# A change to a kernel

A Trainium2 kernel in raw Bass for eight cores. Each change is traced through the code before it is run; then its result is given, and at the end why.

## The inputs

From the reference program:

~~~python
kernel_name = 'mk_conv_preact_d2_conv_nhwc192_r2_f5de6b'
~~~

The reference program's inputs, by name, type and shape, before any split over the cores:

~~~text
x: float32 [16, 32, 32, 96]
L0_conv_Wq: float32 [96, 8, 32]
L0_conv_bq: float32 [8, 32]
L0_conv_Wk: float32 [98, 8, 32]
L0_conv_bk: float32 [8, 32]
L0_conv_Wv: float32 [98, 8, 32]
L0_conv_bv: float32 [8, 32]
L0_conv_Wo: float32 [8, 32, 96]
L0_conv_bo: float32 [96]
L1_conv_A: float32 [96, 96]
L1_conv_Bv: float32 [96]
L1_conv_Cv: float32 [96]
L1_conv_Dv: float32 [96]
L1_conv_res_scale: float32 [1]
~~~

## The kernel

This version passes the check below. Parts that the changes do not touch are left out, as marked.

~~~python
import concourse.bass as bass
from concourse import mybir
from contextlib import ExitStack
def after(eng, semaphore, count):
    if count > 0:
        eng.wait_ge(semaphore, count)
def scan_pieces(chunks, length, groups):
    pieces, place, last = [], {}, length - 1
    def piece(name, powers, to, steps, source, source_step, *needs):
        place[name] = len(pieces)
        pieces.append((powers, to, steps, source, source_step, max([place[n] + 1 for n in needs], default=0)))
    def inside(c):
        return f"inside{next(n for n, (c0, c1) in enumerate(groups) if c0 <= c < c1)}.{last}"
    for j in range(1, length):
        for n, (c0, c1) in enumerate(groups):
            piece(f"inside{n}.{j}", [1], slice(c0, c1), slice(j, j + 1), slice(c0, c1), j - 1, *([f"inside{n}.{j - 1}"] if j > 1 else []))
    for c in range(1, chunks):
        piece(f"end{c}", list(range(1, length + 1)), slice(c, c + 1), slice(0, length), slice(c - 1, c), last,
              inside(0) if c == 1 else f"end{c - 1}", inside(c))
    return pieces
def paired_pieces(chunks, length, groups):
    pieces, place, last = [], {}, length - 1
    ends = slice(last, length)
    def piece(name, power, to, steps, source, source_step, *needs):
        place[name] = len(pieces)
        pieces.append(([power], to, steps, source, source_step, max([place[n] + 1 for n in needs], default=0)))
    def pairs(c0, c1, *needs):
        piece(f"pairs{c0}", length, slice(c0 + 1, c1, 2), ends, slice(c0, c1 - 1, 2), last, *needs)
    def end(c, back, *needs):
        piece(f"end{c}", back * length, slice(c, c + 1), ends, slice(c - back, c - back + 1), last, *needs)
    def rest(c0, c1, power, *needs):
        piece(f"rest{c0}.{power}", power, slice(c0, c1), slice(power - 1, power), slice(c0 - 1, c1 - 1), last, *needs)
    for j in range(1, length):
        for n, (c0, c1) in enumerate(groups):
            piece(f"inside{n}.{j}", 1, slice(c0, c1), slice(j, j + 1), slice(c0, c1), j - 1, *([f"inside{n}.{j - 1}"] if j > 1 else []))
    inside = [f"inside{n}.{last}" for n in range(len(groups))]
    pairs(0, 4, inside[0], inside[1])
    pairs(4, 8, inside[1], inside[2])
    end(3, 2, "pairs0")
    end(2, 1, "pairs0")
    rest(1, 3, 1, "pairs0")
    rest(1, 3, 2, "pairs0")
    end(5, 2, "end3", "pairs4")
    end(4, 1, "end3")
    rest(1, 3, 3, "pairs0")
    rest(3, 5, 1, "end2")
    end(6, 1, "end5")
    end(7, 2, "end5")
    rest(3, 5, 2, "end2")
    rest(3, 5, 3, "end2")
    for power in range(1, length):
        rest(5, 8, power, "end6")
    assert (chunks, groups) == (8, [(0, 2), (2, 5), (5, 8)])
    return pieces
def pieces_through(pieces, chunk):
    return max(n for n, p in enumerate(pieces) if p[1].start <= chunk < p[1].stop) + 1
def conv_attention_scan(nc, ins, out, shape, heads, depth, groups):
    B, H, W, C = shape
    f32 = mybir.dt.float32
    ALU, ACT, AX = mybir.AluOpType, mybir.ActivationFunctionType, mybir.AxisListType
    P = 128
    N_TOK = H * W
    HP, WP = H + 2, W + 2
    BR, BC = 4, 8
    KR, KC = BR + 2, BC + 2
    NB, NQ, NK, KPAD = W // BC, BR * BC, KR * KC, 64
    STRIPS = H // BR
    SLOTS = B * STRIPS
    HG = heads // 2
    QC = NB * NQ
    CA = C + 3
    NSEQ = H + W + 2
    CHUNK = 4
    CHUNKS = H // CHUNK
    HALF = H // 2
    MEMBERS = C // groups
    NJ = N_TOK // P
    K_ROWS = [[(0, 6), (6, 8), (14, 10), (24, 10)], [(0, 10), (10, 12), (22, 12)]]
    VALUE_BUFS = 3
    V_ROWS, V_PAIRS = [(0, 12), (12, 24), (24, HP)], NB // 2
    V_KEYS = KC * max(r1 - r0 for r0, r1 in V_ROWS)
    WIN_SLOTS = [-1, 1, 3, 7, 8, 10]
    V_SLOTS = [0, 0, 1, 2, 4, 5, 7, 8, 9, 10, 11, 12]
    EPS, SCALE = 1e-5, float(depth) ** -0.5
    PADS = 2
# ... lines 86 to 89 left out
    PLACES = ("early", "mid", "late", "end")
    XT_JOBS = [4, 2]
    JOBS = {(-1, n): job for n, job in enumerate([("XT", 0, u) for u in range(XT_JOBS[0])] + [("G1", 0), ("K", 0, 0, 0), ("K", 0, 0, 1)])}
# ... lines 93 to 97 left out
    ORDER = sorted(JOBS, key=lambda at: (at[0], PLACES.index(at[1]) if at[0] >= 0 else at[1]))
    def drained_by_act(job):
        return job[0] == "XT" or (job[0] == "K" and job[3] == 0)
    def done_at(job):
        return [JOBS[at] for at in ORDER].index(job) + 1
    def drains_to(job):
        return sum(drained_by_act(JOBS[at]) == drained_by_act(job) for at in ORDER[:done_at(job)])
    ctx = ExitStack()
    with ctx:
        def sb(name, dims, dt=f32):
            return ctx.enter_context(nc.sbuf_tensor(name, dims, dt))
        def pb(name, banks=1):
            return ctx.enter_context(nc.psum_tensor(name, [P, 512 * banks], f32))
        def sem(name):
            return ctx.enter_context(nc.semaphore(name))
# ... lines 113 to 126 left out
        powers = sb("powers", [C, 8, C])
        made_vecs = sb("made_vecs", [C, 2])
        A1, T1, A2, T2, A3, A4, T4, A8 = range(8)
        POWER = {1: A1, 2: A2, 3: A3, 4: A4, 8: A8}
# ... lines 131 to 142 left out
        DS = depth + 1
# ... lines 144 to 156 left out
        blank = sb("blank", [P, P])
# ... lines 158 to 162 left out
        state = sb("state", [C, 2, CHUNKS, CHUNK, NSEQ])
# ... lines 164 to 172 left out
        pt_ps, op_ps, qt_ps, scan_ps, v_ps, job_ps = (pb(n) for n in ("pt_ps", "op_ps", "qt_ps", "scan_ps", "v_ps", "job_ps"))
        SCAN_BANKS = [[scan_ps], [v_ps, score_banks[0], qt_ps, score_banks[1]]]
        OUT_BANKS = [[job_ps, pt_ps], [op_ps, scan_ps]]
        LAST = SLOTS - 1
        def halves(s):
            return (0, 1) if s == LAST else (None,)
        def count(s, g):
            return s + 1 + (g or 0)
        def heads_of(g):
            return slice(0, heads) if g is None else slice(HG * g, HG * g + HG)
        def pairs_of(g):
            return range(HG) if g is None else range(HG // 2 * g, HG // 2 * (g + 1))
        def scores_of(g):
            banks = score_ps[:, :].rearrange("p (r h k) -> p r h k", r=2, k=KPAD)[:, :, 0:HG, 0:NK]
            return banks if g is None else banks[:, g:g + 1]
        def by_bank(ap, g):
            n = 2 if g is None else 1
            return ap.rearrange("p (r h) k -> p r h k", r=n)
        def pt_bank(g):
            return job_ps if g == 1 else pt_ps
        def o_bank(g):
            return op_ps if g is None else score_banks[g]
        def ot_bank(g):
            return qt_ps[:, 2 * QC:4 * QC] if g is None else pt_bank(g)
        def proj_bank(s):
            return v_ps[0:C, 0:QC] if s in (LAST - 2, LAST) else op_ps[0:C, 3 * QC:4 * QC]
        NORM_ROWS = [[(0, BR + 1), (BR + 1, 3 * BR + 1), (3 * BR + 1, H)], [(0, 2 * BR + 1), (2 * BR + 1, H)]]
        def parts_to(i, row):
            return (len(NORM_ROWS[0]) if i else 0) + next(n + 1 for n, (_, r1) in enumerate(NORM_ROWS[i]) if min(row, H) <= r1)
        BANK_OF = {("XT", 0, 1): score_banks[0], ("XT", 0, 2): score_banks[1], ("XT", 0, 3): qt_ps, ("G1", 0): v_ps, ("K", 0, 0, 1): pt_ps, ("K", 0, 1, 1): scan_ps} | {("K", 1, part, 1): scan_ps for part in range(len(K_ROWS[1]))}
# ... lines 203 to 211 left out
        stats1_done, guarded1, rstd1 = (sem(n) for n in ("stats1_done", "guarded1", "rstd1"))
        stats2_done, averaged2, guarded2, rstd2 = (sem(n) for n in ("stats2_done", "averaged2", "guarded2", "rstd2"))
        members_made = sem("members_made")
        g2_done = sem("g2_done")
# ... lines 216 to 218 left out
        scan_mm = [sem("scan_mm0"), sem("scan_mm1")]
        scan_add = [sem("scan_add0"), sem("scan_add1")]
        gain_ready, line_gain_ready = sem("gain_ready"), sem("line_gain_ready")
        own_ready = [sem("own_ready0"), sem("own_ready1")]
        down_weighed = [sem("down_weighed0"), sem("down_weighed1")]
        down_pool = [sem("down_pool0"), sem("down_pool1")]
        along_weighed, down_dve = sem("along_weighed"), sem("down_dve")
        dr2 = sem("dr2")
        line_terms = [sem("line_terms0"), sem("line_terms1")]
        lines_added = [sem("lines_added0"), sem("lines_added1")]
        last_lines, y_ready = sem("last_lines"), sem("y_ready")
        out_done, out_copied = sem("out_done"), [sem("out_copied0"), sem("out_copied1")]
        tiles_done, tiles_copied = sem("tiles_done"), [sem("tiles_copied0"), sem("tiles_copied1")]
        stored = sem("stored")
        power_done, power_made = sem("power_done"), sem("power_made")
        job_done, act_drained, dve_drained = sem("job_done"), sem("act_drained"), sem("dve_drained")
        parity_made = sem("parity_made")
        x_halves, x_loaded = [sem("x_halves0"), sem("x_halves1")], sem("x_loaded")
        norm_in, mask_in, weights_in, drift_in, scan_in = (sem(n) for n in ("norm_in", "mask_in", "weights_in", "drift_in", "scan_in"))
        pos_in = [sem("pos_in0"), sem("pos_in1")]
        values_zeroed, pads_zeroed, borders_zeroed = (sem(n) for n in ("values_zeroed", "pads_zeroed", "borders_zeroed"))
        blank_zeroed = sem("blank_zeroed")
        DRIFT_IN, WO_IN, SCAN_IN = 32, 32, 32
        lines_in, wo_in, value_weights_in = (sem(n) for n in ("lines_in", "wo_in", "value_weights_in"))
        drift_done, drift_made, lines_made, fixed_made = (sem(n) for n in ("drift_done", "drift_made", "lines_made", "fixed_made"))
        dr_made = sem("dr_made")
        xp_img = [xp[:, i, :].rearrange("p (h w) -> p h w", w=WP) for i in range(2)]
        def key_part(i, part, keys):
            r0, n = K_ROWS[i][part]
            return keys.rearrange("p (r w) -> p r w", w=WP)[:, r0:r0 + n, :]
        def key_bank(i, part, bank):
            n = K_ROWS[i][part][1]
            return bank[:, 0:n * WP].rearrange("p (r w) -> p r w", w=WP)
        def value_parts(s):
            i, n = divmod(s, STRIPS)
            parts = [(len(V_ROWS) * i + g, max(r0, BR * n), min(r1, BR * n + KR)) for g, (r0, r1) in enumerate(V_ROWS)]
            return [p for p in parts if p[1] < p[2]]
        def loads_of(s):
            return 16 * sum(2 * len(value_parts(n)) for n in range(s % VALUE_BUFS, s + 1, VALUE_BUFS))
        def groups_at(slot):
            return [g for g in range(len(WIN_SLOTS)) if WIN_SLOTS[g] == slot]
        def pairs_at(slot):
            return [m for m in range(len(V_SLOTS)) if V_SLOTS[m] == slot]
        def drained(job):
            return act_drained if drained_by_act(job) else dve_drained
        def by_head(scores):
            return scores.rearrange("p (h k) -> p h k", k=KPAD)
        def pair_at(j):
            return 2 * (j % 2) + j // 2
        def columns(i, t0, t1):
            return state[:, i].rearrange("c a j n -> c (a j) n")[:, t0:t1, 0:W]
        def rows(i, t0, t1):
            return state[:, i].rearrange("c a j n -> c (a j) n")[:, t0:t1, W:W + H]
        def diagonal(i, k):
            return state[:, i].rearrange("c a j n -> c (a j) n")[:, :, W + H + k]
        DOWN_CHUNKS = [[(0, 4), (4, 8)], [(0, 2), (2, 4)]]
        LINE_CHUNKS = [(0, 4), (4, 8)]
        TILES = N_TOK // P
        def diagonals(i):
            return state[:, i].rearrange("c a j n -> c n (a j)")[:, W + H:W + H + 2]
        LINES = [slice(0, (W + 1) * (H - 1) + 1, W + 1), slice(W - 1, (W - 1) * H + 1, W - 1)]
        SCAN_GROUPS = [(0, 2), (2, 5), (5, 8)]
        PIECES = [scan_pieces(CHUNKS, CHUNK, [(0, 4), (4, 8)]), paired_pieces(CHUNKS, CHUNK, SCAN_GROUPS)]
        SCAN_FROM = SLOTS - 4
        SCAN_AT = [(SCAN_FROM, 4)] + [(SLOTS - 3, k) for k in range(1, 4)] + [(SLOTS - 2, k) for k in range(4)] + [(LAST, 2)]
        TAIL_PIECES = range(len(SCAN_AT), len(PIECES[0]))
        NORM2_SLOT = STRIPS + 2
        def pieces_at(s, k):
            return [SCAN_AT.index((s, k))] if (s, k) in SCAN_AT else []
        def scan_bank(i, p):
            _, to, steps = PIECES[i][p][:3]
            n, a = steps.stop - steps.start, len(range(to.start, to.stop, to.step or 1))
            return SCAN_BANKS[i][p % len(SCAN_BANKS[i])][0:C, 0:a * n * NSEQ].rearrange("c (a j n) -> c a j n", j=n, n=NSEQ)
        ROUNDS = [[(T1, None, A1)], [(A2, T1, A1), (T2, A1, T1)], [(A3, T1, A2), (A4, T2, A2), (T4, A2, T2)], [(A8, T4, A4)]]
        POWER_SLOT = 3
        block = ctx.enter_context(nc.Block())
        def line_part(k, c0, c1):
            first, step = LINES[k].start, LINES[k].step
            return slice(first + step * CHUNK * c0, first + step * (CHUNK * c1 - 1) + 1, step)
        def tiles_to_store(u):
            n = TILES // 2
            return y_t[1][:, n * u:n * u + n, :], by_token[:, 1, n * C * u:n * C * (u + 1)].rearrange("p (t c) -> p t c", c=C)
        def chunk_rows(c0, c1):
            return slice(W * CHUNK * c0, W * CHUNK * c1)
        def down(i, c0, c1):
            return columns(i, CHUNK * c0, CHUNK * c1)
        def along(i, c0, c1):
            return rows(i, CHUNK * c0, CHUNK * c1).rearrange("c w h -> c h w")
        def by_rows(ap):
            return ap.rearrange("c (h q j) -> c h q j", q=W // NJ, j=NJ)
        def y_half(u):
            n = NJ // 2
            return y_cm[:, :].rearrange("c j (h q) -> c h q j", q=W // NJ)[:, :, :, n * u:n * u + n]
        def half_of(ap, u):
            n = NJ // 2
            return by_rows(ap)[:, :, :, n * u:n * u + n]
        @block.sync
        def _(sp):
            half = slice(NJ // 2 * C, NJ * C)
            sp.dma_start(ident, ins["constants"][:, 0:P]).then_inc(norm_in, 16)
            sp.dma_start(by_token[:, 0, half], x_v[0][:, half]).then_inc(x_halves[1], 16)
            for r in range(2):
                sp.dma_start(wv_rows[:, P * r:P * r + P].rearrange("c (g n) -> c g n", g=2), ins["rows"][:, 0:heads * depth].rearrange("c (g r n) -> c r g n", g=2, r=2)[:, r])\
                    .then_inc(drift_in, 16)
            key_query = slice(0, 2 * heads * depth)
            sp.dma_start(weights[:, 0:2, :].rearrange("c k n -> c (k n)"), ins["weights"][:, key_query]).then_inc(weights_in, 16)
            sp.dma_start(xp[C:CA, 0, :], ins["pos_k"]).then_inc(pos_in[0], 16)
            sp.dma_start(pos, ins["rows"][:, heads * depth:]).then_inc(lines_in, 16)
            sp.dma_start(wv, ins["weights"][:, 2 * heads * depth:]).then_inc(value_weights_in, 16)
            sp.dma_start(fixed_in[:, P:], ins["constants"][:, P:]).then_inc(mask_in, 16)
            sp.dma_start(vecs[:, :], ins["vectors"]).then_inc(scan_in, 16)
            sp.dma_start(powers[:, A1, :], ins["A"]).then_inc(scan_in, 16)
            sp.wait_ge(xp_ready, 1)
            sp.dma_start(by_token[:, 1, :], x_v[1]).then_inc(x_loaded, 16)
            sp.dma_start(xp[C:CA, 1, :], ins["pos_k"]).then_inc(pos_in[1], 16)
            def load_values(s):
                after(sp, pv_done, s - VALUE_BUFS + 1)
                for g, r0, r1 in value_parts(s):
                    sp.wait_ge(v_ready, V_PAIRS * (g + 1))
                    n, first = divmod(s, STRIPS)[1], V_ROWS[g % len(V_ROWS)][0]
                    dst, src = KC * (r0 - BR * n), KC * (r0 - first)
                    for e in range(2):
                        sp.dma_start(v_sb[KPAD * e + dst:KPAD * e + dst + KC * (r1 - r0), s % VALUE_BUFS, :, e].rearrange("k b j d -> k b (j d)"),
                                     v_tok[src:src + KC * (r1 - r0), g % 2, :, e].rearrange("k b j d -> k b (j d)")).then_inc(v_loaded[s % VALUE_BUFS], 16)
            sp.wait_ge(values_zeroed, 1)
            sp.wait_ge(ones_made, 1)
            for s in range(SLOTS):
                load_values(s)
            def store(u):
                sp.wait_ge(out_copied[u], 1)
                half = slice(NJ // 2 * C * u, NJ // 2 * C * (u + 1))
                sp.dma_start(y_v[0][:, half], by_token[:, 0, half]).then_inc(stored, 16)
            store(0)
            sp.wait_ge(tiles_copied[0], 1)
            sp.dma_start(*tiles_to_store(0)).then_inc(stored, 16)
            store(1)
            sp.wait_ge(stored, 16 * 4)
        @block.tensor
        def _(pe):
            def scores(s):
                i, n = divmod(s, STRIPS)
                pe.wait_ge(q_ready, s + 1)
                after(pe, masked, s)
                needed = next(p for p, (r0, rows_) in enumerate(K_ROWS[i]) if BR * n + KR <= r0 + rows_)
                for hg in range(2):
                    pe.wait_ge(drained(("K", i, needed, hg)), drains_to(("K", i, needed, hg)))
                    for r in range(2):
                        part = slice(2 * depth * r, 2 * depth * (r + 1))
                        for b in range(NB):
                            keys = k_bd[part, i, hg].rearrange("p h (r w) -> p h r w", w=WP)
                            keys = keys[:, :, BR * n:BR * n + KR, BC * b:BC * b + KC]
                            dst = score_banks[r][NQ * b:NQ * b + NQ, 2 * KPAD * hg:2 * KPAD * (hg + 1)]
                            dst = by_head(dst)[:, :, 0:NK].rearrange("p h (r w) -> p h r w", w=KC)
                            done = nc.tensor.matmul(dst, q_sb[part, s % 2, hg, NQ * b:NQ * b + NQ], keys, start=True, stop=True)
                done.then_inc(scored, 1)
            def queries(s):
# ... lines 375 to 479 left out
            def power_round(r):
# ... lines 481 to 490 left out
                done.then_inc(power_done, 1)
            def scan_product(i, p):
                nb = len(SCAN_BANKS[i])
                terms, to, steps, source, source_step, needs = PIECES[i][p]
                over_steps = steps.stop - steps.start == len(terms)
                if p == 0:
                    pe.wait_ge(power_made, len(ROUNDS))
                    pe.wait_ge(in_pool[i], 2 - i)
                if i == 0 and p < 2:
                    pe.wait_ge(in_dve[0], p + 1)
                    pe.wait_ge(in_act[0], p + 1)
                if i == 1 and p < 3:
                    pe.wait_ge(in_dve[1], p + 2)
                    pe.wait_ge(in_act[1], p + 1)
                after(pe, scan_add[i], max(needs, p - nb + 1))
                for n, power in enumerate(terms):
                    dst = scan_bank(i, p)[:, :, n, :] if over_steps else scan_bank(i, p)[:, n:n + 1, 0, :]
                    done = nc.tensor.matmul(dst, powers[:, POWER[power], :], state[:, i, source, source_step, :], start=True, stop=True)
                done.then_inc(scan_mm[i], 1)
            def out_transposes(u):
                pe.wait_ge(y_ready, u + 1)
                for j in range(NJ // 2):
                    done = nc.tensor.transpose(OUT_BANKS[0][u][:, C * j:C * j + C], y_cm[:, u * (NJ // 2) + j, :], ident[0:C, 0:C])
                done.then_inc(out_done, 1)
            def tile(t):
                return OUT_BANKS[1][2 * t // TILES][:, C * (t % (TILES // 2)):C * (t % (TILES // 2) + 1)]
            def open_tiles(u):
                nc.tensor.matmul(tile(TILES // 2 * u), blank[:, :], blank[:, 0:C], start=True, stop=False)
            def out_own(u):
                if u == 0:
                    pe.wait_ge(lines_added[1], 2)
                    pe.wait_ge(down_pool[1], len(DOWN_CHUNKS[1]))
                else:
                    pe.wait_ge(last_lines, 2)
                for t in range(TILES // 2 * u, TILES // 2 * (u + 1)):
                    done = nc.tensor.matmul(tile(t), own[:, 1, P * t:P * t + P], ident[0:C, 0:C], start=False, stop=t == TILES // 2 * (u + 1) - 1, is_transpose=True)
                done.then_inc(tiles_done, 1)
            def out_rows(u):
                pe.wait_ge(scan_add[1], len(PIECES[1]))
                for h in range(H // 2 * u, H // 2 * (u + 1)):
                    part = slice(W * (h % CHUNK), W * (h % CHUNK) + W)
                    nc.tensor.matmul(tile(h // CHUNK)[part], rows(1, 0, W)[:, :, h], c_diag[:, :], start=False, stop=False)
            def drift_sources():
                pe.wait_ge(drift_in, DRIFT_IN)
                for g in range(2):
                    done = nc.tensor.transpose(op_ps[:, 2 * g:2 * g + 2], wv_rows[:, P * g:P * g + P], ident[0:2, 0:2])
                done.then_inc(drift_done, 1)
            def drift_product():
                pe.wait_ge(drift_made, 1)
                pe.wait_ge(wo_in, WO_IN)
                for g in range(2):
                    done = nc.tensor.matmul(op_ps[0:2, P:P + C], wv_pos[:, g, :], wo[:, g, :], start=(g == 0), stop=(g == 1))
                done.then_inc(drift_done, 1)
            def drift_lines():
                pe.wait_ge(drift_made, 2)
                pe.wait_ge(lines_in, 16)
                nc.tensor.matmul(op_ps[0:C, 2 * P:2 * P + W + H], drift[:, :], pos[:, :], start=True, stop=True).then_inc(drift_done, 1)
            def keep_busy(n, bank):
                for _ in range(n):
                    nc.tensor.matmul(bank[:, 0:P], blank[:, :], blank[:, :], start=True, stop=True)
# ... lines 551 to 617 left out
            turn(LAST - 1)
            rest = iter(TAIL_PIECES)
            turn(LAST, 0)
            scan_product(0, next(rest))
            turn(LAST, 1)
            project(LAST - 1)
            project(LAST)
            scan_product(0, next(rest))
            pe.wait_ge(stats2_done, 2 * STATS2)
            group_statistics(op_ps, stats2[:, 1]).then_inc(g2_done, 1)
            scan_product(0, next(rest))
            keep_busy(4, job_ps)
            scan_product(0, next(rest))
            keep_busy(1, job_ps)
            pe.wait_ge(dr_made, 1)
            for p in range(len(PIECES[1])):
                scan_product(1, p)
            pe.wait_ge(averaged2, 1)
            open_tiles(0)
            pe.wait_ge(scan_add[0], len(PIECES[0]))
            open_tiles(1)
            out_rows(0)
            out_own(0)
            out_transposes(0)
            out_rows(1)
            out_own(1)
            out_transposes(1)
        @block.scalar
        def _(act):
            def windows(g):
                i, part = divmod(g, len(V_ROWS))
                r0, r1 = V_ROWS[part]
                act.wait_ge(xp_ready, parts_to(i, r1 - 1))
                after(act, v_done, V_PAIRS * (g - 1))
                first = xp_img[i][:, r0:r1, 0:KC]
                src = bass.AP(tensor=first.tensor, offset=first.offset, ap=[first.ap[0], [BC, NB], [WP, r1 - r0], [1, KC]])
                nc.scalar.activation(xw[:, g % 2, :, 0:KC * (r1 - r0)].rearrange("p b (r w) -> p b r w", w=KC), src, ACT.Copy).then_inc(win_ready, 1)
            def exps(s, g=None):
                act.wait_ge(shifted, count(s, g))
                pr = probs[:, s % 2, heads_of(g), 0:NK]
                nc.scalar.activation(pr, pr, ACT.Exp, scale=SCALE).then_inc(exped, 1)
            def q_copy(s):
                after(act, scored, s - 1)
                act.wait_ge(q_done, s + 1)
                nc.scalar.activation(q_sb[:, s % 2].rearrange("p g q -> p (g q)"), qt_ps[:, 0:2 * QC], ACT.Copy).then_inc(q_ready, 1)
            def v_copy(m):
                g, pair = divmod(m, V_PAIRS)
# ... lines 665 to 678 left out
            def ot_copy(s, g=None):
                after(act, projected, s - 1)
                act.wait_ge(turned, count(s, g))
                h0, h1 = (0, 2) if g is None else (g, g + 1)
                nc.scalar.activation(ot_sb[:, s % 2, h0:h1].rearrange("p g q -> p (g q)"), ot_bank(g)[:, QC * h0:QC * h1], ACT.Copy).then_inc(ot_ready, 1)
            def drain_job(job):
                bank = BANK_OF.get(job, job_ps)
                act.wait_ge(job_done, done_at(job))
                if job[0] == "XT":
# ... lines 688 to 690 left out
                    src = bank[0:C, 0:P * n].rearrange("c (j p) -> c p j", p=P)
                    nc.scalar.activation(dst, src, ACT.Copy).then_inc(act_drained, 1)
                else:
                    _, i, part, hg = job
# ... lines 695 to 705 left out
            def scan_inputs(i, t0, t1):
                act.wait_ge(scale2, i + 1)
                tokens = x1[:, i, :].rearrange("c (h w) -> c h w", w=W)
                nc.scalar.activation(rows(i, t0, t1).rearrange("c w h -> c h w"), tokens[:, :, t0:t1], ACT.Identity, bias=b_bv[:, i, :], scale=s_bv[:, i, :])\
                    .then_inc(in_act[i], 1)
            def own_lines():
                act.wait_ge(line_gain_ready, 2)
                act.wait_ge(own_ready[1], 1)
                for line in LINES:
                    nc.scalar.activation(own[:, 1, line], x1[:, 1, line], ACT.Identity, bias=gain[:, 1, 3:4], scale=gain[:, 1, 2:3]).then_inc(own_ready[1], 1)
            def own_part(i):
                act.wait_ge(gain_ready, 2 * (i + 1))
                nc.scalar.activation(own[:, i, :], x1[:, i, :], ACT.Identity, bias=gain[:, i, 1:2], scale=gain[:, i, 0:1]).then_inc(own_ready[i], 1)
            def weigh_down(i, c0, c1):
                act.wait_ge(scan_add[i], pieces_through(PIECES[i], c1 - 1))
                after(act, down_pool[0], i * len(DOWN_CHUNKS[0]))
                dst = weighed[:, 0, chunk_rows(c0, c1)].rearrange("c (h w) -> c h w", w=W)
                nc.scalar.activation(dst, down(i, c0, c1), ACT.Copy, scale=cvec).then_inc(down_weighed[i], 1)
            def weigh_along(c0, c1):
                act.wait_ge(scan_add[0], pieces_through(PIECES[0], c1 - 1))
                dst = weighed[:, 1, :].rearrange("c (h w) -> c w h", w=W)[:, CHUNK * c0:CHUNK * c1, :]
                nc.scalar.activation(dst, rows(0, CHUNK * c0, CHUNK * c1), ACT.Copy, scale=cvec).then_inc(along_weighed, 1)
            def weigh_lines(i, c0, c1):
                act.wait_ge(scan_add[i], pieces_through(PIECES[i], c1 - 1))
                part = slice(CHUNK * c0, CHUNK * c1)
                nc.scalar.activation(weighed_lines[:, i, :, part], diagonals(i)[:, :, part], ACT.Copy, scale=cvec).then_inc(line_terms[i], 1)
            def out_copy(u):
                act.wait_ge(out_done, u + 1)
                n = NJ // 2 * C
                nc.scalar.activation(by_token[:, 0, u * n:u * n + n], OUT_BANKS[0][u][:, 0:n], ACT.Copy).then_inc(out_copied[u], 1)
            def tiles_copy():
                act.wait_ge(tiles_done, 2)
                n = TILES // 2 * C
                nc.scalar.activation(by_token[:, 1, n:2 * n], OUT_BANKS[1][1][:, 0:n], ACT.Copy).then_inc(tiles_copied[1], 1)
                act.wait_ge(tiles_copied[1], 1)
                act.dma_start(*tiles_to_store(1)).then_inc(stored, 16)
            half = slice(0, NJ // 2 * C)
            act.dma_start(by_token[:, 0, half], x_v[0][:, half]).then_inc(x_halves[0], 16)
            act.wait_ge(blank_zeroed, 1)
            nc.scalar.activation(first_exp[:, :], blank[:, 0:1], ACT.Exp)
            for hg in range(2):
                act.dma_start(wo[2 * depth * hg:2 * depth * (hg + 1)], ins["wo"].rearrange("(r n) (g c) -> n g r c", r=2, g=2)[:, hg]).then_inc(wo_in, 16)
# ... lines 748 to 751 left out
            for g in range(2):
                done = nc.scalar.activation(wv_pos[:, g, :], op_ps[:, 2 * g:2 * g + 2], ACT.Copy)
            done.then_inc(drift_made, 1)
            act.wait_ge(pos_in[0], 16)
# ... lines 756 to 792 left out
                ot_copy(LAST, g)
            weigh_down(0, *DOWN_CHUNKS[0][0])
            weigh_along(*DOWN_CHUNKS[0][0])
            for c0, c1 in SCAN_GROUPS:
                scan_inputs(1, CHUNK * c0, CHUNK * c1)
            weigh_down(0, *DOWN_CHUNKS[0][1])
            weigh_lines(0, 0, CHUNKS)
            own_part(1)
            weigh_along(*DOWN_CHUNKS[0][1])
            own_lines()
            weigh_down(1, *DOWN_CHUNKS[1][0])
            weigh_down(1, *DOWN_CHUNKS[1][1])
            weigh_lines(1, *LINE_CHUNKS[0])
            out_copy(0)
            tiles_copy()
        @block.vector
        def _(dve):
            def add_mask(s, g=None):
                after(dve, transposed, s - 1)
                dve.wait_ge(scored, s + 1)
                nc.vector.tensor_tensor(by_bank(probs[:, s % 2, heads_of(g), 0:NK], g), scores_of(g), by_bank(mask[:, heads_of(g)], g), ALU.add)\
                    .then_inc(masked, 1)
            def drift_lines():
                dve.wait_ge(scan_in, SCAN_IN)
                dve.wait_ge(drift_done, 3)
                terms = op_ps[0:C, 2 * P:2 * P + W + H]
                nc.vector.tensor_scalar(lines[:, 0:W], terms[:, 0:W], bovec, None, ALU.add)
                nc.vector.tensor_copy(lines[:, W:W + H], terms[:, W:W + H]).then_inc(lines_made, 1)
            def maxima(s, g=None):
                dve.wait_ge(masked, count(s, g))
                after(dve, shifted, s - 1)
                nc.vector.tensor_reduce(mx[:, s % 2, heads_of(g)], probs[:, s % 2, heads_of(g), 0:NK], AX.X, ALU.max).then_inc(maxed, 1)
            def normalize_heads(s, g=None):
                order = "p (h d) -> p h d"
# ... lines 827 to 832 left out
                nc.vector.tensor_tensor(o_sb[:, s % 2, :].rearrange(order, d=depth)[:, heads_of(g)], o_heads,
                                        rsum[:, s % 2, heads_of(g)].unsqueeze(2).broadcast_to(list(o_heads.shape)), ALU.mult).then_inc(o_ready, 1)
            def add_residual(s):
                i, n = divmod(s, STRIPS)
# ... lines 837 to 844 left out
            def moments2(i, k):
                n = N_TOK // STATS2
                dve.wait_ge(x1_ready, STRIPS * i + (k + 1) * STRIPS // STATS2)
                nc.vector.bn_stats(stats2[:, i, k, :], x1[:, i, n * k:n * k + n]).then_inc(stats2_done, 1)
            def group_moments(gn, bank, parts, averaged, made):
                nc.vector.bn_aggr(gn[:, 0:2], bank[0:C, 0:MEMBERS * parts * 6]).then_inc(averaged[0], 1)
                dve.wait_ge(*averaged)
                nc.vector.tensor_scalar(gn[:, 2:3], gn[:, 1:2], EPS, None, ALU.add).then_inc(made, 1)
            def normalize(i, part):
                r0, r1 = NORM_ROWS[i][part]
                dve.wait_ge(rstd1, i + 1)
                nc.vector.tensor_scalar(xp_img[i][0:C, 1 + r0:1 + r1, 1:W + 1], x_cm[:, W * r0:W * r1].rearrange("c (h w) -> c h w", w=W),
                                        gn1[:, 0:1], gn1[:, 3:4], ALU.subtract, ALU.mult).then_inc(xp_ready, 1)
            def drain_keys(job):
# ... lines 859 to 863 left out
                nc.vector.tensor_tensor(dst, bank[:, 0:WP * n].unsqueeze(1).broadcast_to([P, 2, WP * n]),
                                        parity[:, :].unsqueeze(2).broadcast_to([P, 2, WP * n]), ALU.mult).then_inc(dve_drained, 1)
            def job_slot(s, where):
                job = JOBS.get((s, where), ("none",))
# ... lines 868 to 879 left out
            def scan_inputs(i, t0, t1):
                dve.wait_ge(scale2, i + 1)
                tokens = x1[:, i, :].rearrange("c (h w) -> c h w", w=W)
                nc.vector.tensor_scalar(columns(i, t0, t1), tokens[:, t0:t1], mean2[:, i, :], s_bv[:, i, :], ALU.subtract, ALU.mult)\
                    .then_inc(in_dve[i], 1)
            def scan_sum(i, p):
                dve.wait_ge(scan_mm[i], p + 1)
                _, to, steps = PIECES[i][p][:3]
                dst = state[:, i, to, steps, :]
                nc.vector.tensor_tensor(dst, dst, scan_bank(i, p), ALU.add).then_inc(scan_add[i], 1)
            def add_down(c0, c1):
                dve.wait_ge(scan_add[1], len(PIECES[1]))
                dve.wait_ge(own_ready[1], 3)
                part = own[:, 1, chunk_rows(c0, c1)].rearrange("c (h w) -> c h w", w=W)
                nc.vector.scalar_tensor_tensor(part, down(1, c0, c1), cvec, part, ALU.mult, ALU.add).then_inc(down_dve, 1)
            def add_lines(c0, c1):
                dve.wait_ge(down_dve, 1)
                for k in range(2):
                    part = own[:, 1, line_part(k, c0, c1)]
                    nc.vector.scalar_tensor_tensor(part, diagonal(1, k)[:, CHUNK * c0:CHUNK * c1], cvec, part, ALU.mult, ALU.add).then_inc(last_lines, 1)
            def tiles_copy():
                dve.wait_ge(tiles_done, 1)
                n = TILES // 2 * C
                nc.vector.tensor_copy(by_token[:, 1, 0:n], OUT_BANKS[1][0][:, 0:n]).then_inc(tiles_copied[0], 1)
            def out_copy(u):
                dve.wait_ge(out_done, u + 1)
                n = NJ // 2 * C
                nc.vector.tensor_copy(by_token[:, 0, u * n:u * n + n], OUT_BANKS[0][u][:, 0:n]).then_inc(out_copied[u], 1)
            def line_gains():
                dve.wait_ge(dr2, 2)
                nc.vector.tensor_scalar(gain[:, 1, 2:3], s_dr[:, 1, :], 3.0, 1.0, ALU.mult, ALU.add).then_inc(line_gain_ready, 1)
                nc.vector.scalar_tensor_tensor(gain[:, 1, 3:4], s_dr[:, 1, :], -3.0, mean2[:, 1, :], ALU.mult, ALU.mult).then_inc(line_gain_ready, 1)
            def power_copy(r):
                dve.wait_ge(power_done, r + 1)
                first, n = ROUNDS[r][0][0], len(ROUNDS[r])
                assert [x[0] for x in ROUNDS[r]] == list(range(first, first + n))
                nc.vector.tensor_copy(powers[:, first:first + n, :].rearrange("c k n -> c (k n)"), scan_ps[0:C, 0:C * n]).then_inc(power_made, 1)
            nc.vector.memset(blank[:, :], 0.0).then_inc(blank_zeroed, 1)
            dve.wait_ge(norm_in, 16)
            nc.vector.tensor_reduce(parity[:, :], ident.rearrange("p (a e d) -> p e a d", e=2, d=depth), AX.XY, ALU.add).then_inc(parity_made, 1)
            of_group = ident[0:C, 0:C].rearrange("p (g m) -> p m g", m=MEMBERS).unsqueeze(3)
            nc.vector.tensor_copy(members[:, :, :].rearrange("p m (g k) -> p m g k", k=MEMBERS),
                                  of_group.broadcast_to([C, MEMBERS, groups, MEMBERS])).then_inc(members_made, 1)
            for u in range(XT_JOBS[0]):
                dve.wait_ge(job_done, u + 1)
# ... lines 925 to 933 left out
            dve.wait_ge(drift_done, 2)
            nc.vector.tensor_scalar(drift[:, :], op_ps[0:2, P:P + C], -1.0, None, ALU.mult).then_inc(drift_made, 1)
            normalize(0, 2)
            dve.wait_ge(mask_in, 16)
# ... lines 938 to 999 left out
            moments2(1, 3)
            scan_sum(0, next(rest))
            dve.wait_ge(g2_done, 1)
            group_moments(gn2[:, 1, :], op_ps, STATS2, (averaged2, 1), guarded2)
            scan_sum(0, next(rest))
            scales(1)
            for n, (c0, c1) in enumerate(SCAN_GROUPS):
                scan_inputs(1, CHUNK * c0, CHUNK * c1)
                if n == 0:
                    nc.vector.tensor_scalar(diagonal(1, 1), x1[:, 1, LINES[1]], mean2[:, 1, :], s_bv[:, 1, :], ALU.subtract, ALU.mult)\
                        .then_inc(in_dve[1], 1)
                    scan_sum(0, next(rest))
            for p in range(len(PIECES[1])):
                scan_sum(1, p)
                if p == 1:
                    line_gains()
            add_down(*LINE_CHUNKS[-1])
            add_lines(*LINE_CHUNKS[-1])
            tiles_copy()
            out_copy(1)
        @block.gpsimd
        def _(pool):
            def shift(s, g=None):
                pool.wait_ge(maxed, count(s, g))
                scores = probs[:, s % 2, heads_of(g), 0:NK]
                nc.gpsimd.tensor_tensor(scores, scores, mx[:, s % 2, heads_of(g)].unsqueeze(2).broadcast_to(list(scores.shape)), ALU.subtract)\
                    .then_inc(shifted, 1)
            def inverse_root(gn, made):
                nc.gpsimd.tensor_tensor(gn[:, 3:4], gn[:, 2:3], minus_half[:, :], ALU.pow).then_inc(made, 1)
            def add_down(i, n):
                part = chunk_rows(*DOWN_CHUNKS[i][n])
                pool.wait_ge(own_ready[i], 1 if i == 0 else 3)
                pool.wait_ge(down_weighed[i], n + 1)
                nc.gpsimd.tensor_tensor(own[:, i, part], own[:, i, part], weighed[:, 0, part], ALU.add).then_inc(down_pool[i], 1)
            def scan_inputs(i):
                pool.wait_ge(scale2, i + 1)
                for k, line in enumerate(LINES[:2 - i]):
                    nc.gpsimd.tensor_scalar(diagonal(i, k), x1[:, i, line], mean2[:, i, :], s_bv[:, i, :], ALU.subtract, ALU.mult)\
                        .then_inc(in_pool[i], 1)
            def drift_scale(i):
                pool.wait_ge(rstd2, i + 1)
                pool.wait_ge(dr_made, 1)
                nc.gpsimd.tensor_tensor(s_dr[:, i, :], gn2[:, i, 3:4], drvec, ALU.mult).then_inc(dr2, 1)
            def gains(i):
                pool.wait_ge(dr2, i + 1)
                nc.gpsimd.tensor_scalar(gain[:, i, 0:1], s_dr[:, i, :], 2.0, 1.0, ALU.mult, ALU.add).then_inc(gain_ready, 1)
                nc.gpsimd.tensor_scalar(gain[:, i, 1:2], s_dr[:, i, :], -2.0, mean2[:, i, :], ALU.mult, ALU.mult).then_inc(gain_ready, 1)
            def own_lines():
                pool.wait_ge(dr2, 1)
                for k, line in enumerate(LINES):
                    nc.gpsimd.tensor_scalar(direct[:, k, :], x1[:, 0, line], mean2[:, 0, :], s_dr[:, 0, :], ALU.subtract, ALU.mult).then_inc(line_terms[0], 1)
            def add_lines(i, source, c0, c1):
                for k in range(2):
                    part = own[:, i, line_part(k, c0, c1)]
                    nc.gpsimd.tensor_tensor(part, part, source[:, k, CHUNK * c0:CHUNK * c1], ALU.add).then_inc(lines_added[i], 1)
            def finish(u):
                pool.wait_ge(along_weighed, len(DOWN_CHUNKS[0]))
                pool.wait_ge(lines_added[0], 4)
                nc.gpsimd.tensor_tensor(y_half(u), half_of(weighed[:, 1, :], u), half_of(own[:, 0, :], u), ALU.add).then_inc(y_ready, 1)
            def residual(i):
                if i == 1:
                    pool.wait_ge(act_drained, drains_to(("XT", 1, 1)))
                nc.gpsimd.tensor_tensor(x_res[:, i, :], x_cm[:, :], fixed[:, :], ALU.add).then_inc(res_ready, 1)
# ... lines 1063 to 1074 left out
            nc.gpsimd.tensor_tensor(fixed[:, :].rearrange("c (h w) -> c h w", w=W), of_columns.broadcast_to([C, H, W]),
                                    of_rows.broadcast_to([C, H, W]), ALU.add).then_inc(fixed_made, 1)
            pool.wait_ge(fixed_made, 1)
            for s in range(1, SLOTS):
# ... lines 1079 to 1102 left out
            inverse_root(gn2[:, 1, :], rstd2)
            scan_inputs(1)
            drift_scale(1)
            gains(1)
            add_down(0, 1)
            pool.wait_ge(down_pool[0], len(DOWN_CHUNKS[0]))
            pool.wait_ge(line_terms[0], 3)
            add_lines(0, weighed_lines[:, 0], 0, CHUNKS)
            finish(0)
            add_down(1, 0)
            add_down(1, 1)
            pool.wait_ge(down_pool[1], 2)
            pool.wait_ge(line_terms[1], 1)
            add_lines(1, weighed_lines[:, 1], *LINE_CHUNKS[0])
            finish(1)
CORES, GROUPS = 8, 32
def shape_constants(h, w):
    import numpy as _np
    br, bc, pad = 4, 8, 64
    kr, kc = br + 2, bc + 2
    r, q, a, b = _np.meshgrid(_np.arange(br), _np.arange(bc), _np.arange(kr), _np.arange(kc), indexing="ij")
    near = (a >= r) & (a <= r + 2) & (b >= q) & (b <= q + 2)
    mask = _np.full((br * bc, pad), -1e30)
    mask[:, :kr * kc] = _np.where(near.reshape(br * bc, kr * kc), 0, -1e30)
    rows, cols = _np.meshgrid(_np.arange(-1, h + 1) - (h - 1) / 2, _np.arange(-1, w + 1) - (w - 1) / 2, indexing="ij")
    pos_k = _np.stack([cols, rows, _np.ones_like(rows)])
    pos_q = _np.zeros((2, w + h))
    pos_q[0, :w], pos_q[1, w:] = cols[0, 1:-1], rows[1:-1, 0]
    constants = _np.concatenate([_np.eye(128), _np.tile(mask, (w // bc, 1))], axis=1)
    f = lambda v: _np.ascontiguousarray(v, dtype=_np.float32)
    return {"pos_k": f(pos_k.reshape(3, -1)), "pos_q": f(pos_q), "constants": f(constants)}
def kernel(**inputs):
# ... lines 1135 to 1143 left out
    constants = shape_constants(h, w)
    def rows_of(name, blank):
        weights = given["L0_conv_W" + name].reshape(-1, hd)
        return _np.concatenate([weights, _np.zeros((blank, hd), weights.dtype), given["L0_conv_b" + name].reshape(1, hd)], axis=0)
# ... lines 1148 to 1159 left out
    args = {n.removeprefix("in_"): nc.dram_tensor(n, a.shape, _mybir.dt.from_np(a.dtype), kind="ExternalInput").ap() for n, a in shards[0].items()}
    out = nc.dram_tensor("out_0", (per, h, w, c), _mybir.dt.float32, kind="ExternalOutput").ap()
# ... lines 1162 to 1165 left out
~~~

## The check

Each version is built for the chip and then run in the instruction-level simulator with its race detector on. The run must end, and the outputs must be finite and agree with the reference within bounds. A version can fail by a data race, a semaphore race, a deadlock, NaN or inf, wrong values, a read of memory that it has not written, or a refusal by the build. The simulator fills memory that was never written with NaN and refuses most reads of bytes that still belong to an earlier tile. The race detector takes semaphore waits and drains, with what follows from them, as order. Queue order serves between TensorE's matmuls and transposes, except in the row-tile case below; on another engine it does not order a compute instruction's write after an earlier compute instruction's read, whatever the distance. It also counts as data races, when nothing orders them, two engines on one PSUM bank and 32-partition quadrant, reads included; two matmuls from different row tiles of one tiling mode into one bank and quadrant; and two Pool instructions in which different Q7 cores both read or both write the same 16 partitions, the cores being counted from each operand's start partition. A wait on an engine's compute instruction covers its earlier compute instructions. Most reads of SBUF or PSUM bytes last written under another tensor's name are refused, padding included.

## Change 1, to the kernel above

~~~diff
--- before.py
+++ after.py
@@ -38,22 +38,18 @@
     pairs(4, 8, inside[1], inside[2])
     end(3, 2, "pairs0")
     end(2, 1, "pairs0")
-    rest(1, 3, 1, "pairs0")
-    rest(1, 3, 2, "pairs0")
     end(5, 2, "end3", "pairs4")
     end(4, 1, "end3")
-    rest(1, 3, 3, "pairs0")
-    rest(3, 5, 1, "end2")
     end(6, 1, "end5")
     end(7, 2, "end5")
-    rest(3, 5, 2, "end2")
-    rest(3, 5, 3, "end2")
     for power in range(1, length):
         rest(5, 8, power, "end6")
     assert (chunks, groups) == (8, [(0, 2), (2, 5), (5, 8)])
     return pieces
-def pieces_through(pieces, chunk):
-    return max(n for n, p in enumerate(pieces) if p[1].start <= chunk < p[1].stop) + 1
+def pieces_over(pieces, c0, c1):
+    return max(n for n, p in enumerate(pieces) if p[1].start < c1 and c0 < p[1].stop) + 1
+def piece_of(pieces, to, step):
+    return max(n for n, p in enumerate(pieces) if p[1] == to and p[2].stop == step + 1) + 1
 def conv_attention_scan(nc, ins, out, shape, heads, depth, groups):
     B, H, W, C = shape
     f32 = mybir.dt.float32
@@ -228,9 +224,10 @@
         lines_added = [sem("lines_added0"), sem("lines_added1")]
         last_lines, y_ready = sem("last_lines"), sem("y_ready")
         out_done, out_copied = sem("out_done"), [sem("out_copied0"), sem("out_copied1")]
-        tiles_done, tiles_copied = sem("tiles_done"), [sem("tiles_copied0"), sem("tiles_copied1")]
+        tiles_done, tiles_copied = [sem("tiles_done0"), sem("tiles_done1")], [sem("tiles_copied0"), sem("tiles_copied1")]
         stored = sem("stored")
         power_done, power_made = sem("power_done"), sem("power_made")
+        rests_opened, rests_seeded, rests_done, rests_made = (sem(n) for n in ("rests_opened", "rests_seeded", "rests_done", "rests_made"))
         job_done, act_drained, dve_drained = sem("job_done"), sem("act_drained"), sem("dve_drained")
         parity_made = sem("parity_made")
         x_halves, x_loaded = [sem("x_halves0"), sem("x_halves1")], sem("x_loaded")
@@ -279,10 +276,18 @@
         LINES = [slice(0, (W + 1) * (H - 1) + 1, W + 1), slice(W - 1, (W - 1) * H + 1, W - 1)]
         SCAN_GROUPS = [(0, 2), (2, 5), (5, 8)]
         PIECES = [scan_pieces(CHUNKS, CHUNK, [(0, 4), (4, 8)]), paired_pieces(CHUNKS, CHUNK, SCAN_GROUPS)]
+        RESTS = [(1, 3), (3, 5)]
+        REST_BANKS = [op_ps, scan_ps]
+        REST_NEEDS = [slice(1, 4, 2), slice(2, 3)]
         SCAN_FROM = SLOTS - 4
         SCAN_AT = [(SCAN_FROM, 4)] + [(SLOTS - 3, k) for k in range(1, 4)] + [(SLOTS - 2, k) for k in range(4)] + [(LAST, 2)]
         TAIL_PIECES = range(len(SCAN_AT), len(PIECES[0]))
         NORM2_SLOT = STRIPS + 2
+        def rest_bank(n):
+            c0, c1 = RESTS[n]
+            return REST_BANKS[n][0:C, 0:(c1 - c0) * (CHUNK - 1) * NSEQ].rearrange("c (a j n) -> c a j n", j=CHUNK - 1, n=NSEQ)
+        def rest_state(n):
+            return state[:, 1, slice(*RESTS[n]), 0:CHUNK - 1, :]
         def pieces_at(s, k):
             return [SCAN_AT.index((s, k))] if (s, k) in SCAN_AT else []
         def scan_bank(i, p):
@@ -349,9 +354,9 @@
                 half = slice(NJ // 2 * C * u, NJ // 2 * C * (u + 1))
                 sp.dma_start(y_v[0][:, half], by_token[:, 0, half]).then_inc(stored, 16)
             store(0)
+            store(1)
             sp.wait_ge(tiles_copied[0], 1)
             sp.dma_start(*tiles_to_store(0)).then_inc(stored, 16)
-            store(1)
             sp.wait_ge(stored, 16 * 4)
         @block.tensor
         def _(pe):
@@ -514,7 +519,24 @@
                 done.then_inc(out_done, 1)
             def tile(t):
                 return OUT_BANKS[1][2 * t // TILES][:, C * (t % (TILES // 2)):C * (t % (TILES // 2) + 1)]
+            def open_rests(n):
+                if n == 0:
+                    pe.wait_ge(averaged2, 1)
+                else:
+                    pe.wait_ge(scan_add[0], len(PIECES[0]))
+                c0, c1 = RESTS[n]
+                width = (c1 - c0) * (CHUNK - 1) * NSEQ
+                nc.tensor.matmul(REST_BANKS[n][0:C, 0:width], blank[:, 0:C], blank[:, 0:1].broadcast_to([P, width]), start=True, stop=False).then_inc(rests_opened, 1)
+            def rest_products(n):
+                c0, c1 = RESTS[n]
+                pe.wait_ge(scan_add[1], piece_of(PIECES[1], REST_NEEDS[n], CHUNK - 1))
+                pe.wait_ge(rests_seeded, n + 1)
+                for j in range(CHUNK - 1):
+                    done = nc.tensor.matmul(rest_bank(n)[:, :, j, :], powers[:, POWER[j + 1], :], state[:, 1, c0 - 1:c1 - 1, CHUNK - 1, :],
+                                            start=False, stop=j == CHUNK - 2)
+                done.then_inc(rests_done, 1)
             def open_tiles(u):
+                pe.wait_ge(rests_made, u + 1)
                 nc.tensor.matmul(tile(TILES // 2 * u), blank[:, :], blank[:, 0:C], start=True, stop=False)
             def out_own(u):
                 if u == 0:
@@ -524,9 +546,10 @@
                     pe.wait_ge(last_lines, 2)
                 for t in range(TILES // 2 * u, TILES // 2 * (u + 1)):
                     done = nc.tensor.matmul(tile(t), own[:, 1, P * t:P * t + P], ident[0:C, 0:C], start=False, stop=t == TILES // 2 * (u + 1) - 1, is_transpose=True)
-                done.then_inc(tiles_done, 1)
+                done.then_inc(tiles_done[u], 1)
             def out_rows(u):
                 pe.wait_ge(scan_add[1], len(PIECES[1]))
+                pe.wait_ge(rests_made, len(RESTS))
                 for h in range(H // 2 * u, H // 2 * (u + 1)):
                     part = slice(W * (h % CHUNK), W * (h % CHUNK) + W)
                     nc.tensor.matmul(tile(h // CHUNK)[part], rows(1, 0, W)[:, :, h], c_diag[:, :], start=False, stop=False)
@@ -630,18 +653,28 @@
             scan_product(0, next(rest))
             keep_busy(1, job_ps)
             pe.wait_ge(dr_made, 1)
-            for p in range(len(PIECES[1])):
+            ends = next(p for p, piece in enumerate(PIECES[1]) if len(range(CHUNKS)[piece[1]]) == 2 and piece[1].step)
+            scan_product(1, 0)
+            open_rests(0)
+            open_rests(1)
+            for p in range(1, ends + 4):
                 scan_product(1, p)
-            pe.wait_ge(averaged2, 1)
+            rest_products(0)
+            for p in range(ends + 4, ends + 6):
+                scan_product(1, p)
+            rest_products(1)
+            for p in range(ends + 6, ends + 8):
+                scan_product(1, p)
+            out_transposes(0)
+            for p in range(ends + 8, len(PIECES[1])):
+                scan_product(1, p)
             open_tiles(0)
-            pe.wait_ge(scan_add[0], len(PIECES[0]))
             open_tiles(1)
             out_rows(0)
+            out_rows(1)
+            out_transposes(1)
+            out_own(1)
             out_own(0)
-            out_transposes(0)
-            out_rows(1)
-            out_own(1)
-            out_transposes(1)
         @block.scalar
         def _(act):
             def windows(g):
@@ -717,24 +750,32 @@
                 act.wait_ge(gain_ready, 2 * (i + 1))
                 nc.scalar.activation(own[:, i, :], x1[:, i, :], ACT.Identity, bias=gain[:, i, 1:2], scale=gain[:, i, 0:1]).then_inc(own_ready[i], 1)
             def weigh_down(i, c0, c1):
-                act.wait_ge(scan_add[i], pieces_through(PIECES[i], c1 - 1))
+                act.wait_ge(scan_add[i], pieces_over(PIECES[i], c0, c1))
                 after(act, down_pool[0], i * len(DOWN_CHUNKS[0]))
                 dst = weighed[:, 0, chunk_rows(c0, c1)].rearrange("c (h w) -> c h w", w=W)
                 nc.scalar.activation(dst, down(i, c0, c1), ACT.Copy, scale=cvec).then_inc(down_weighed[i], 1)
             def weigh_along(c0, c1):
-                act.wait_ge(scan_add[0], pieces_through(PIECES[0], c1 - 1))
+                act.wait_ge(scan_add[0], pieces_over(PIECES[0], c0, c1))
                 dst = weighed[:, 1, :].rearrange("c (h w) -> c w h", w=W)[:, CHUNK * c0:CHUNK * c1, :]
                 nc.scalar.activation(dst, rows(0, CHUNK * c0, CHUNK * c1), ACT.Copy, scale=cvec).then_inc(along_weighed, 1)
             def weigh_lines(i, c0, c1):
-                act.wait_ge(scan_add[i], pieces_through(PIECES[i], c1 - 1))
+                act.wait_ge(scan_add[i], pieces_over(PIECES[i], c0, c1))
                 part = slice(CHUNK * c0, CHUNK * c1)
                 nc.scalar.activation(weighed_lines[:, i, :, part], diagonals(i)[:, :, part], ACT.Copy, scale=cvec).then_inc(line_terms[i], 1)
             def out_copy(u):
                 act.wait_ge(out_done, u + 1)
                 n = NJ // 2 * C
                 nc.scalar.activation(by_token[:, 0, u * n:u * n + n], OUT_BANKS[0][u][:, 0:n], ACT.Copy).then_inc(out_copied[u], 1)
+            def seed_rests(n):
+                c0, c1 = RESTS[n]
+                act.wait_ge(rests_opened, n + 1)
+                act.wait_ge(scan_add[1], max(piece_of(PIECES[1], slice(*group), j) for group in SCAN_GROUPS if group[0] < c1 and c0 < group[1] for j in range(1, CHUNK - 1)))
+                nc.scalar.activation(rest_bank(n), rest_state(n), ACT.Copy).then_inc(rests_seeded, 1)
+            def rest_copy(n):
+                act.wait_ge(rests_done, n + 1)
+                nc.scalar.activation(rest_state(n), rest_bank(n), ACT.Copy).then_inc(rests_made, 1)
             def tiles_copy():
-                act.wait_ge(tiles_done, 2)
+                act.wait_ge(tiles_done[1], 1)
                 n = TILES // 2 * C
                 nc.scalar.activation(by_token[:, 1, n:2 * n], OUT_BANKS[1][1][:, 0:n], ACT.Copy).then_inc(tiles_copied[1], 1)
                 act.wait_ge(tiles_copied[1], 1)
@@ -799,7 +840,12 @@
             weigh_lines(0, 0, CHUNKS)
             own_part(1)
             weigh_along(*DOWN_CHUNKS[0][1])
+            for n in range(len(RESTS)):
+                seed_rests(n)
             own_lines()
+            for n in range(len(RESTS)):
+                rest_copy(n)
+            act.wait_ge(rests_made, len(RESTS))
             weigh_down(1, *DOWN_CHUNKS[1][0])
             weigh_down(1, *DOWN_CHUNKS[1][1])
             weigh_lines(1, *LINE_CHUNKS[0])
@@ -889,6 +935,7 @@
                 nc.vector.tensor_tensor(dst, dst, scan_bank(i, p), ALU.add).then_inc(scan_add[i], 1)
             def add_down(c0, c1):
                 dve.wait_ge(scan_add[1], len(PIECES[1]))
+                dve.wait_ge(rests_made, len(RESTS))
                 dve.wait_ge(own_ready[1], 3)
                 part = own[:, 1, chunk_rows(c0, c1)].rearrange("c (h w) -> c h w", w=W)
                 nc.vector.scalar_tensor_tensor(part, down(1, c0, c1), cvec, part, ALU.mult, ALU.add).then_inc(down_dve, 1)
@@ -898,7 +945,7 @@
                     part = own[:, 1, line_part(k, c0, c1)]
                     nc.vector.scalar_tensor_tensor(part, diagonal(1, k)[:, CHUNK * c0:CHUNK * c1], cvec, part, ALU.mult, ALU.add).then_inc(last_lines, 1)
             def tiles_copy():
-                dve.wait_ge(tiles_done, 1)
+                dve.wait_ge(tiles_done[0], 1)
                 n = TILES // 2 * C
                 nc.vector.tensor_copy(by_token[:, 1, 0:n], OUT_BANKS[1][0][:, 0:n]).then_inc(tiles_copied[0], 1)
             def out_copy(u):
@@ -1015,8 +1062,8 @@
                     line_gains()
             add_down(*LINE_CHUNKS[-1])
             add_lines(*LINE_CHUNKS[-1])
+            out_copy(1)
             tiles_copy()
-            out_copy(1)
         @block.gpsimd
         def _(pool):
             def shift(s, g=None):
@@ -1109,12 +1156,12 @@
             pool.wait_ge(line_terms[0], 3)
             add_lines(0, weighed_lines[:, 0], 0, CHUNKS)
             finish(0)
+            finish(1)
             add_down(1, 0)
             add_down(1, 1)
             pool.wait_ge(down_pool[1], 2)
             pool.wait_ge(line_terms[1], 1)
             add_lines(1, weighed_lines[:, 1], *LINE_CHUNKS[0])
-            finish(1)
 CORES, GROUPS = 8, 32
 def shape_constants(h, w):
     import numpy as _np
~~~

### Trace

1. The hunks in order.
 - `paired_pieces`: the five `rest` calls for chunks 1..4 go; `pieces_through` becomes `pieces_over`, and `piece_of` is new.
 - Semaphores: `tiles_done` splits into two; `rests_opened`, `rests_seeded`, `rests_done` and `rests_made` are added.
 - `RESTS`, `REST_BANKS` (`op_ps`, `scan_ps`), `REST_NEEDS`, `rest_bank` and `rest_state` are added.
 - sync: `store(1)` moves before the tile store.
 - tensor: `open_rests` and `rest_products` are added, `open_tiles` and `out_rows` get waits, and the tail is reordered.
 - scalar: `pieces_over` is used; `seed_rests`, `rest_copy` and a `rests_made` wait are added.
 - vector: `add_down` gets a wait, `tiles_copy` waits on `tiles_done[0]`, and `out_copy(1)` moves earlier.
 - gpsimd: `finish(1)` moves earlier.

2. Numbering of `PIECES[1]`. Inside j=1: 0,1,2; j=2: 3,4,5; j=3: 6,7,8. pairs0=9, pairs4=10, end3=11, end2=12, end5=13, end4=14, end6=15, end7=16, rest5 powers 1..3 = 17,18,19. Length 20. `ends` is the first piece covering two chunks with a step: inside0 is `slice(0, 2)` with step None, so it is skipped, and `slice(1, 4, 2)` gives ends=9. PE issues 0, then 1..12, rest 0, 13..14, rest 1, 15..16, `out_transposes(0)`, 17..19. All 20 are issued once and in order, matching the vector loop.

3. Are the removed products all replaced? The old ones added A^power of chunk c-1's last step to step power-1, for chunks 1,2 and 3,4. `rest_products(n)` runs j=0..2 with `POWER[j + 1]` (1, 2, 3) and source chunks c0-1..c1-2 at step 3. For n=0 the sources are 0,1; for n=1 they are 2,3. These are the same terms.

4. Are the sources final? n=0 waits `piece_of(..., slice(1,4,2), 3)`: piece 9, value 10. Chunk 0 ended at piece 6 and chunk 1 at piece 9. n=1 waits for `slice(2, 3)`: piece 12, value 13. Chunk 3 is final at piece 11 and chunk 2 at 12. Both are met by pieces already issued.

5. Does the seed survive accumulation? `open_rests` uses `start=True` over width 2*3*NSEQ. CHUNKS=8 gives H=32, and with W=32 NSEQ=66, so width 396 of 512 columns. The Trainium skill's PSUM page says ScalarE writes leave the written bits alone and a later matmul without the first flag adds where the bit is set. The opening zero matmul sets the bits on columns 0..395, then ACT writes the state there, then three `start=False` products add onto it. A `start=True` in between on the same bank would break this. Products 1..19 use `v_ps`, the score banks and `qt_ps`; `out_transposes(0)` uses `job_ps`; `open_tiles(0)` waits for `rests_made` 1. Nothing clears the bits.

6. Operands. The opening matmul reads stationary `blank[:, 0:C]` and moving `blank[:, 0:1]` broadcast by step 0, an SBUF read of zeroed memory. The ACT outputs are fp32, in PSUM and SBUF. `rest_bank(n)[:, :, j, :]` is [C,2,66], as is the moving state. All are legal.

7. Do seeds read finished values? For n=0 the groups (0,2) and (2,5) overlap, j is 1 or 2, and the largest is piece 4: `scan_add[1]` 5. Steps 0..2 of chunks 1,2 end with inside0.2 (piece 3) and inside1.2 (piece 4). For n=1 only (2,5): again 5. Step 0 inputs: columns are earlier on DVE; ACT's own rows are covered since product 2 waited `in_act[1]` 3 and piece 4 follows it; diagonals since product 0 waited `in_pool[1]` 1 and `in_dve[1]` 2.

8. Does the copy back race? `rest_copy` waits `rests_done`, behind `scan_add[1]` 10, so all inside sums (0..8) are over. Later DVE sums on chunks 2..4 touch only step 3, and 17..19 touch chunks 5..7. Later PE products read step 3. `rest_state` is steps 0..2, disjoint in bytes. The seed's read precedes the copy's write through `rests_seeded` and `rests_done`.

9. Banks. `op_ps`: its last printed reader is DVE's `bn_aggr`, giving `averaged2` 1, and `open_rests(0)` waits for it. `scan_ps`: `open_rests(1)` waits `scan_add[0]` 13, the last read of image 0 products. ACT's seed waits `rests_opened`, PE waits `rests_seeded`, ACT waits `rests_done`, and `open_tiles(u)` waits `rests_made` u+1. Each handover on a bank is ordered. ACT copying `op_ps` while PE fills `scan_ps` is two banks.

10. Consumers of the new ACT-written state. `out_rows` waits `scan_add[1]` 20 and `rests_made` 2. ACT waits `rests_made` 2 before `weigh_down(1, ...)` and `weigh_lines(1, ...)`. DVE's `add_down` on chunks 4..7 waits 2, and `add_lines` follows on DVE. `pieces_over` for image 1: (0,2) gives piece 9, value 10; (2,4) gives end2, value 13; (0,4) gives 13. Image 0: (0,4) gives end3, index 8, value 9; (4,8) gives 13. Every chunk's step 3 is final at those values.

11. Could the tail wait in a ring? PE at `rest_products(0)` needs seeds. ACT first needs `scan_add[0]` 13, `gain_ready` 4 from Pool, then `scan_add[1]` 5. DVE's last image 0 sum sits before its group 1 inputs and needs only products PE issued earlier. `own_lines` needs `line_gain_ready` 2, made by DVE after piece 1. `out_transposes(0)` needs `finish(0)`: `along_weighed` 2 and `lines_added[0]` 4, both from work before ACT's seeds. `weigh_down(1, ...)` needs `down_pool[0]` 2, from Pool before `finish`. No back edge.

12. The very end. DVE runs `add_down`, `add_lines`, `out_copy(1)`, `tiles_copy`. PE runs both `out_rows`, `out_transposes(1)` (`y_ready` 2, before Pool's image 1 additions), `out_own(1)` (`last_lines` 2, earlier than `out_copy(1)`), then `out_own(0)` (`lines_added[1]` 2, `down_pool[1]` 2). ACT's `out_copy(0)` needs only `out_done` 1. With split `tiles_done`, ACT reads `scan_ps` after [1] and DVE reads `op_ps` after [0], which suits the swapped order. sync waits `out_copied[1]`, then `tiles_copied[0]`; four stores reach 64.

13. Does the early `finish(1)` use finished data? It needs `weighed[:, 1]` and `own[:, 0]`, both complete under the waits for `finish(0)`; image 1's additions touch `own[:, 1]` and `weighed[:, 0]`. It writes the other half of `y_cm` than the one PE reads in `out_transposes(0)`. `pt_ps` readers of the last slot come before ACT's `along_weighed` in ACT order; `pt_copy` is left out, though `turned` work follows it.

14. Tiles. `open_tiles(u)` clears the bank's bits and writes zeros to its first tile, so leftovers from the rests in the tiles are overwritten there by the opening matmul and in the other tiles by the first row products, and the transposes add onto the row products. Interleaving the two banks changes nothing within either.

15. Weighing: no step leaves a fault. The riskiest new access is ACT seeding PSUM inside an open accumulation group, closed by the opening matmul with `start=True` and by `pe.wait_ge(rests_seeded, n + 1)`. The next is the copy back into `state`, closed by the `rests_made` waits. The version is expected to pass.

Verdict before the run: it passes the check (chance of passing: 88 in 100).

### Result

The version passed the check. It also gave the right result on a Trainium2 chip.

## Why change 1 passed

A near version failed with a data race:

~~~text
PsumBankConflict: PSUM bank conflict (core 0): DVE READ(op_ps) and the earlier PE WRITE(op_ps) both use PSUM bank 3, partitions 0-31, and nothing orders them: the earlier instruction is PE instruction #884 and engine DVE is only synchronized with PE instructions through #880.
Prior Instruction I-1457 :  PE Matmult out=[dt.float32@op_ps_set+288:[[512, 128], [1, 96]]] in=[dt.float32@fixed_in_set:[[192, 96], [1, 96]], dt.float32@own_set+1408:[[2048, 96], [1, 128]]] start_tensor_calc=False stop_tensor_calc=True is_transpose=True tile_size=(128, 128) tile_position=(0, 0)  update:S[tiles_done]++1
[cut]
~~~

From that version to this one:

~~~diff
--- before.py
+++ after.py
@@ -225,5 +225,5 @@
         last_lines, y_ready = sem("last_lines"), sem("y_ready")
         out_done, out_copied = sem("out_done"), [sem("out_copied0"), sem("out_copied1")]
-        tiles_done, tiles_copied = sem("tiles_done"), [sem("tiles_copied0"), sem("tiles_copied1")]
+        tiles_done, tiles_copied = [sem("tiles_done0"), sem("tiles_done1")], [sem("tiles_copied0"), sem("tiles_copied1")]
         stored = sem("stored")
         power_done, power_made = sem("power_done"), sem("power_made")
@@ -547,5 +547,5 @@
                 for t in range(TILES // 2 * u, TILES // 2 * (u + 1)):
                     done = nc.tensor.matmul(tile(t), own[:, 1, P * t:P * t + P], ident[0:C, 0:C], start=False, stop=t == TILES // 2 * (u + 1) - 1, is_transpose=True)
-                done.then_inc(tiles_done, 1)
+                done.then_inc(tiles_done[u], 1)
             def out_rows(u):
                 pe.wait_ge(scan_add[1], len(PIECES[1]))
@@ -776,5 +776,5 @@
                 nc.scalar.activation(rest_state(n), rest_bank(n), ACT.Copy).then_inc(rests_made, 1)
             def tiles_copy():
-                act.wait_ge(tiles_done, 2)
+                act.wait_ge(tiles_done[1], 1)
                 n = TILES // 2 * C
                 nc.scalar.activation(by_token[:, 1, n:2 * n], OUT_BANKS[1][1][:, 0:n], ACT.Copy).then_inc(tiles_copied[1], 1)
@@ -946,5 +946,5 @@
                     nc.vector.scalar_tensor_tensor(part, diagonal(1, k)[:, CHUNK * c0:CHUNK * c1], cvec, part, ALU.mult, ALU.add).then_inc(last_lines, 1)
             def tiles_copy():
-                dve.wait_ge(tiles_done, 1)
+                dve.wait_ge(tiles_done[0], 1)
                 n = TILES // 2 * C
                 nc.vector.tensor_copy(by_token[:, 1, 0:n], OUT_BANKS[1][0][:, 0:n]).then_inc(tiles_copied[0], 1)
~~~

The place most easily broken is the swapped tail: PE now issues `out_own(1)` before `out_own(0)`, while DVE copies bank `op_ps` and ACT copies `scan_ps`. The code decides it. With one shared `tiles_done`, the first increment comes from `out_own(1)`, so DVE's `dve.wait_ge(tiles_done, 1)` passes when only the `scan_ps` tiles are finished. PE's transposes of `out_own(0)` into `op_ps` may still be running.

The near version's message shows this pair: DVE READ(`op_ps`) against PE instruction #884, a transpose that updates `tiles_done`, with DVE synchronized only through #880. The four transposes of `out_own(0)` fit between those two numbers. The PSUM page's rule, that two engines on one bank and quadrant at once collide, makes it a chip hazard as well.

Here `done.then_inc(tiles_done[u], 1)` with `dve.wait_ge(tiles_done[0], 1)` ties DVE to `out_own(0)`, and `act.wait_ge(tiles_done[1], 1)` ties ACT to `out_own(1)`. The kernel before the change kept one semaphore safely because it issued `out_own(0)` first.

The in-bank seeding holds too. `open_rests` sets the written bits, ACT seeds the bank after `rests_opened`, and the `start=False` products wait for `rests_seeded`.

The trace in hindsight. The forecast was right. Step 12 decided the tail: it tied the split `tiles_done` to the order of `out_own(1)` before `out_own(0)`. Steps 5, 8 and 9 closed the seeding and the bank handovers. Recounted: 20 pieces, `ends` 9, width 396, waits 10, 13 and 5, four stores giving 64. Step 1 miscounts: the diff removes six `rest` calls for chunks 1..4, three powers for each of the two chunk pairs, not five; the later steps do not rest on that count, and step 3 covers all six. Step 13 rested partly on the left-out `pt_copy`, and step 15 ranked the seeding above the reordered completion where the near version failed. The result settles the doubt about `pt_ps` for the check. The chip run gave the right values.

To carry over. When a change swaps the order of two producers that increment one counting semaphore, recheck which producer each `wait_ge` value now stands for, above all where the consumers read different PSUM banks.
